# Two Mamba scan layers with routed expert layers over image tokens

A Trainium2 kernel in raw Bass, and a series of changes to it. Each change is traced through the code, then its result is given.

Each of two layers runs a selective scan (`mamba`), a router, a set of experts and a combine step. `mamba` handles NT = 24 tiles of T = 384 columns in pairs: TensorE projects into PSUM banks, ScalarE evaluates SiLU, the softplus pieces and the decays, VectorE runs `times_b` and `scan`, and GpSimd multiplies by C and forms part of the driven input. The SP queue stores `bc` and `dw` to DRAM and loads them back spread over the partitions as `cbq` and `dwq`. Buffers such as `u` and `dwq` have two slots chosen by `r`, `da` rotates through three PSUM banks, `dbu` has six slots, and `bc` and the softplus buffers exist once. Ordering between the engines comes from hand-written semaphores, and in the tile loops their counts grow with the tile index.

## The inputs

The reference program's inputs, by name, type and shape:

~~~text
x: float32 [4, 256, 24, 24]
L0_conv_global_token: float32 [1, 1, 64]
L0_conv_in_proj_w: float32 [256, 64]
L0_conv_conv_w: float32 [128, 4]
L0_conv_conv_b: float32 [128]
L0_conv_x_proj_w: float32 [36, 128]
L0_conv_dt_proj_w: float32 [128, 4]
L0_conv_dt_proj_b: float32 [128]
L0_conv_A_log: float32 [128, 16]
L0_conv_D: float32 [128]
L0_conv_out_proj_w: float32 [64, 128]
L0_ffn_gate_w: float32 [8, 256]
L0_ffn_w1: float32 [8, 1024, 256]
L0_ffn_w2: float32 [8, 256, 1024]
L1_conv_global_token: float32 [1, 1, 64]
L1_conv_in_proj_w: float32 [256, 64]
L1_conv_conv_w: float32 [128, 4]
L1_conv_conv_b: float32 [128]
L1_conv_x_proj_w: float32 [36, 128]
L1_conv_dt_proj_w: float32 [128, 4]
L1_conv_dt_proj_b: float32 [128]
L1_conv_A_log: float32 [128, 16]
L1_conv_D: float32 [128]
L1_conv_out_proj_w: float32 [64, 128]
L1_ffn_gate_w: float32 [8, 256]
L1_ffn_w13_weight: float32 [8, 1024, 256]
L1_ffn_w2_weight: float32 [8, 256, 512]
~~~

## The kernel

This version passes the check below. Parts that the changes do not touch are left out, as marked.

~~~python
from contextlib import ExitStack, contextmanager
import concourse.bass as bass
from concourse import mybir
F32 = mybir.dt.float32
BF16 = mybir.dt.bfloat16
U32 = mybir.dt.uint32
ALU = mybir.AluOpType
ACT = mybir.ActivationFunctionType
AX = mybir.AxisListType.X
P = 128
BATCH, SIDE = 4, 24
PIX = SIDE * SIDE
TOK = BATCH * PIX
ROWS = 4
PT = ROWS * SIDE
T = 4 * PT
NT = TOK // PT
TPB = PIX // PT
N = 16
TAPS = 4
E = 8
Q = 4
QW = P // Q
QR = Q + 1
DA_RING = 3
PAD = 2
IMG = PAD + 2 * PIX
EXP_LN, SILU = "natural_log_exp_and_others", "silu_and_others"
PACK = {}
# ... lines 30 to 34 left out
PACKW = _at
@contextmanager
def semaphores(nc):
    made = []
    def new(name):
        made.append(nc.alloc_semaphore(name))
        return made[-1]
# ... lines 42 to 44 left out
def wait(eng, sem, count):
    if isinstance(count, int) and count <= 0:
        return
    eng.wait_ge(sem, count)
def tile_pairs(eng, body):
    body(0)
    with eng.Fori(1, NT // 2 - 1) as p:
        body(p)
    body(NT // 2 - 1)
class Norm:
    def __init__(self, nc, m, L, ctx, new, eps, bank, ready, tok=None):
# ... lines 56 to 60 left out
        self.sq = ctx.enter_context(nc.sbuf_tensor(f"{L}_sq", [P, 2, 2, self.W], F32))
        self.rs = ctx.enter_context(nc.sbuf_tensor(f"{L}_rs", [P, 3, self.W], F32))
        self.steps = self.NB + 2
    def block_of(self, q):
        W = self.W
# ... lines 66 to 69 left out
    def rows(self, v):
        return v.rearrange("p (h w) -> p h w", w=self.IN)
# ... lines 72 to 112 left out
    def scalar(self, act, q):
# ... lines 114 to 120 left out
        if 0 < q <= self.NB:
            b = q - 1
            act.wait_ge(sem["var"], b + 1)
            wait(act, sem["norm"], b - 2)
            nc.scalar.activation(rs[:, b % 3, :], self.var_ps(b), ACT.Ln, bias=self.eps).then_inc(sem["ln"], 1)
            act.wait_ge(sem["ln"], b + 1)
            nc.scalar.activation(rs[:, b % 3, :], rs[:, b % 3, :], ACT.Exp, scale=-0.5).then_inc(sem["rstd"], 1)
def layer_norm(nc, m, L, eps, tok=None, loads=(), x_in=None, settled=()):
    def ready(eng, q):
        if x_in and q % 2 == 0:
            eng.wait_ge(x_in[q // 2], 16)
    with ExitStack() as ctx:
        norm = Norm(nc, m, L, ctx, ctx.enter_context(semaphores(nc)), eps, 0, ready, tok)
        block = ctx.enter_context(nc.Block())
        @block.sync
        def _(sp):
            for dst, src, s in loads:
                sp.dma_start(dst, src).then_inc(s, 16)
            for s in settled:
                sp.wait_ge(s, 16)
        @block.tensor
        def _(pe):
            for q in range(norm.steps):
                norm.tensor(pe, q)
        @block.vector
        def _(dve):
            norm.vector_heads(dve)
            for q in range(norm.steps):
                norm.vector(dve, q)
        @block.scalar
        def _(act):
            nc.scalar.preload_act_table_set(EXP_LN)
            for q in range(norm.steps):
                norm.scalar(act, q)
def softplus_heads(nc, act, sem, s, ps, bias, k):
    def absolute():
        nc.scalar.activation(s["a"], ps, ACT.Abs, bias=bias).then_inc(sem["abs"], 1)
    def relu():
        nc.scalar.activation(s["r"], ps, ACT.Relu, bias=bias).then_inc(sem["relu"], 1)
    def decayed():
        act.wait_ge(sem["abs"], k + 1)
        nc.scalar.activation(s["e"], s["a"], ACT.Exp, scale=-1.0).then_inc(sem["e"], 1)
    def plus_one():
        act.wait_ge(sem["e"], k + 1)
        nc.scalar.activation(s["f"], s["e"], ACT.Identity, bias=1.0).then_inc(sem["f"], 1)
    def minus_one():
        act.wait_ge(sem["f"], k + 1)
        nc.scalar.activation(s["g"], s["f"], ACT.Identity, bias=-1.0).then_inc(sem["g"], 1)
    def log():
        act.wait_ge(sem["f"], k + 1)
        nc.scalar.activation(s["l"], s["f"], ACT.Ln).then_inc(sem["l"], 1)
    return absolute, relu, decayed, plus_one, minus_one, log
def mamba(nc, m, L, wp):
    X, Xn, ps, ident, same = m["X"], m["Xn"], m["ps"], m["ident"], m["same"]
    def par(name, rows=P):
        a, b = PACK[name]
        return wp[0:rows, a:b]
# ... lines 178 to 180 left out
    FOLDS = ((0, 1, 0), (1, 1, 1), (2, 0, 0), (3, 0, 1), (4, 0, 2))
    with ExitStack() as ctx:
        new = ctx.enter_context(semaphores(nc))
        def sb(name, shape, dt=F32):
            return ctx.enter_context(nc.sbuf_tensor(f"{L}_{name}", shape, dt))
        sem = {k: new(f"{L}_{k}") for k in
               ("u_in z_in u zs bc dt_in bc_out abs relu e f g l lost dt dt_out w b dbu dbu_p da scan carry hc y yz out "
                "res").split()}
        tsem = {k: new(f"{L}_tok_{k}") for k in ("abs", "relu", "e", "f", "g", "l", "sum", "w")}
        s_tok, s_fold, s_negA = new(f"{L}_tok"), new(f"{L}_fold"), new(f"{L}_negA")
        s_cb_row = [new(f"{L}_cb_stored{r}") for r in range(2)]
        s_dw_row = [new(f"{L}_dw_stored{r}") for r in range(2)]
        s_cb = [new(f"{L}_cb_spread{r}") for r in range(2)]
        s_dw = [new(f"{L}_dw_spread{r}") for r in range(2)]
        fold = sb("fold", [P, 5, P])
        diagD = sb("diagD", [P, P])
        negA = sb("negA", [P, 2, N])
        w_dt = sb("w_dt", [P, P])
        carry = sb("carry", [P, 2, N])
        tok = sb("tok", [P, 16])
        ln_one = sb("ln_one", [P, 2])
        u = sb("u", [P, 2, T])
        zs = sb("zs", [P, 2, T])
        sp = {k: sb("sp_" + k, [P, T]) for k in "arefgl"}
        bc = sb("bc", [P, T])
        dw = sb("dw", [P, 2, T])
        cbq = sb("cbq", [P, 2, QR, T])
# ... lines 208 to 214 left out
        def bank(k, w=T):
            return ps[:, k, 0:w]
        def da(r, c):
            return bank((r * N + c) % DA_RING)
        def b_ps(r, k):
            return bank(3 + (r + k) % 2)
# ... lines 221 to 225 left out
        def spread(v):
            return v.unsqueeze(1).to_broadcast([P, 2, T])
        block = ctx.enter_context(nc.Block())
        @block.tensor
        def _(pe):
            def u_in(t, img, which):
                if 0 in which:
                    wait(pe, sem["w"], t)
                    wait(pe, sem["dt_out"], t)
                for k in which:
                    g, j, back = FOLDS[k]
                    mm = nc.tensor.matmul(ua_ps[:, j * (T // 2):(j + 1) * (T // 2)], fold[:, g, :],
                                          column(t, img, back), start=(k in (0, 2)), stop=(k in (1, 4)))
                if 4 in which:
                    mm.then_inc(sem["u_in"], 1)
            def z_in(t, img):
                for j in range(2):
                    mm = nc.tensor.matmul(zb_ps[:, j * (T // 2):(j + 1) * (T // 2)], w_z[:, j, :],
                                          column(t, img, 0), start=True, stop=True)
                mm.then_inc(sem["z_in"], 1)
            def project_bc(t, r):
                pe.wait_ge(sem["u"], t + 1)
                nc.tensor.matmul(zb_ps[0:Q * QR, :], par("bc"), u[:, r, :], start=True, stop=True).then_inc(sem["bc"], 1)
            def project_dt(t, r):
                pe.wait_ge(sem["u"], t + 1)
                nc.tensor.matmul(ua_ps, w_dt[:], u[:, r, :], start=True, stop=True).then_inc(sem["dt_in"], 1)
            def add_relu(t):
                pe.wait_ge(sem["relu"], t + 1)
                nc.tensor.matmul(ua_ps, ident[:], sp["r"][:], start=True, stop=False)
            def add_log(t):
                pe.wait_ge(sem["l"], t + 1)
                nc.tensor.matmul(ua_ps, ident[:], sp["l"][:], start=False, stop=False)
                pe.wait_ge(sem["lost"], t + 1)
                nc.tensor.matmul(ua_ps, ident[:], sp["a"][:], start=False, stop=True).then_inc(sem["dt"], 1)
            def spread_b(t, r, k):
                wait(pe, sem["dbu"], 6 * t + 2 * k - 2)
                nc.tensor.matmul(b_ps(r, k), w_b[:, k, :], u[:, r, :], start=True, stop=True).then_inc(sem["b"], 1)
            def skip(t, r):
                wait(pe, sem["yz"], t)
                nc.tensor.matmul(y_ps, diagD[:], u[:, r, :], start=True, stop=False)
            def sum_y(t, r, k):
                pe.wait_ge(sem["hc"], 8 * t + 2 * k + 2)
                for g in range(Q):
                    mm = nc.tensor.matmul(y_ps[g * QW:(g + 1) * QW, :], same[:, 0:QW], hc[:, (k % 2) * Q + g, :],
                                          start=False, stop=(k == Q - 1))
                mm.then_inc(sem["y"], 1)
            def project_out(t):
                pe.wait_ge(sem["yz"], t + 1)
                for j in range(2):
                    mm = nc.tensor.matmul(zb_ps[:, 0:T // 2], w_out[:, j, :], js(yz[:])[:, j, :],
                                          start=(j == 0), stop=(j == 1))
                mm.then_inc(sem["out"], 1)
            nc.tensor.matmul(bank(0, P), par("xdt", 4), par("dtw", 4), start=True, stop=True).then_inc(s_tok, 1)
            pe.wait_ge(s_fold, 2)
            nc.tensor.matmul(bank(1, 1), fold[:, 0, :], par("tok"), start=True, stop=True).then_inc(s_tok, 1)
            u_in(0, 0, range(5))
            z_in(0, 0)
            pe.wait_ge(s_tok, 4)
            project_dt(0, 0)
            pe.wait_ge(sem["zs"], 1)
            project_bc(0, 0)
            nc.tensor.matmul(bank(4, 1), w_dt[:], tok[:, 0:1], start=True, stop=True).then_inc(s_tok, 1)
            for k in range(Q):
                nc.tensor.matmul(ps[:, 5, k:k + 1], w_b[:, k, :], tok[:, 0:1], start=True, stop=True)
# ... lines 290 to 292 left out
            project_dt(1, 1)
            pe.wait_ge(sem["bc_out"], 1)
            project_bc(1, 1)
            spread_b(0, 0, 0)
            pe.wait_ge(tsem["w"], 1)
            mm = nc.tensor.matmul(ps[:, 5, Q:2 * Q], same[:, 0:P], tok[:, 12:16], start=True, stop=True)
            mm.then_inc(s_tok, 1)
            spread_b(0, 0, 1)
            pe.wait_ge(s_tok, 7)
            def tile(t, r, img1, img2, more):
                first = isinstance(t, int) and t == 0
                if more:
                    add_relu(t + 1)
                    add_log(t + 1)
                if not first:
                    sum_y(t - 1, 1 - r, Q - 1)
                spread_b(t, r, 2)
                if more == 2:
                    u_in(t + 2, img2, (0, 1))
                if not first:
                    if more:
                        pe.wait_ge(sem["bc_out"], t + 2)
                    else:
                        pe.wait_ge(sem["zs"], t + 1)
                    project_out(t - 1)
                skip(t, r)
                if more == 2:
                    u_in(t + 2, img2, (2, 3, 4))
                sum_y(t, r, 0)
                if more:
                    spread_b(t + 1, 1 - r, 0)
                    wait(pe, sem["bc_out"], t + 2)
                    wait(pe, sem["res"], t)
                    z_in(t + 1, img1)
                sum_y(t, r, 1)
                if more:
                    spread_b(t + 1, 1 - r, 1)
                if more == 2:
                    project_dt(t + 2, r)
                    pe.wait_ge(sem["zs"], t + 2)
                    project_bc(t + 2, r)
                sum_y(t, r, 2)
            def pair(p):
                last = isinstance(p, int) and p == NT // 2 - 1
                tile(2 * p, 0, p // (TPB // 2), (p + 1) // (TPB // 2), 1 if last else 2)
                tile(2 * p + 1, 1, (p + 1) // (TPB // 2), (p + 1) // (TPB // 2), 0 if last else 2)
            tile_pairs(pe, pair)
            sum_y(NT - 1, 1, Q - 1)
            pe.wait_ge(sem["res"], NT - 1)
            project_out(NT - 1)
        @block.scalar
        def _(act):
            heads = {k: v[:] for k, v in sp.items()}
            def silu_u(t, r):
                act.wait_ge(sem["u_in"], t + 1)
                nc.scalar.activation(js(u[:, r, :]), ua_ps.rearrange("p (j s) -> p j s", j=2), ACT.Silu,
                                     bias=par("conv_b")).then_inc(sem["u"], 1)
            def silu_z(t, r):
                act.wait_ge(sem["z_in"], t + 1)
                wait(act, sem["yz"], t - 1)
                nc.scalar.activation(js(zs[:, r, :]), zb_ps.rearrange("p (j s) -> p j s", j=2), ACT.Silu
                                     ).then_inc(sem["zs"], 1)
            def take_bc(t, before):
                act.wait_ge(sem["bc"], t + 1)
                for s, count in before:
                    wait(act, s, count)
                nc.scalar.copy(bc[0:Q * QR, :], zb_ps[0:Q * QR, :]).then_inc(sem["bc_out"], 1)
            def take_dt(t, before):
                act.wait_ge(sem["dt"], t + 1)
                for s, count in before:
                    wait(act, s, count)
                nc.scalar.activation(dw[:, 0, :], ua_ps, ACT.Identity, bias=ln_one[:, 1:2]).then_inc(sem["dt_out"], 1)
            def steps(t):
                return softplus_heads(nc, act, sem, heads, ua_ps, par("dt_b"), t)
            def dt_head(t):
                act.wait_ge(sem["dt_in"], t + 1)
                wait(act, sem["dt"], t)
                steps(t)[0]()
                steps(t)[1]()
            def decay(t, r, p, c):
                at = r * N + c
                if c == 0:
                    act.wait_ge(s_dw[r], 64 * (p + 1))
                if at < DA_RING:
                    wait(act, sem["scan"], 2 * N * p + (-1, 0, -2)[at])
                else:
                    act.wait_ge(sem["scan"], 2 * N * p + at - DA_RING + 1)
                nc.scalar.activation(da(r, c), dwq[:, r, c % Q, 0, :], ACT.Exp, scale=negA[:, 0, c:c + 1]
                                     ).then_inc(sem["da"], 1)
            nc.scalar.preload_act_table_set(EXP_LN)
            nc.scalar.activation(negA[:, 1, :], par("A"), ACT.Exp).then_inc(s_negA, 1)
            act.wait_ge(s_negA, 1)
            nc.scalar.mul(negA[:, 0, :], negA[:, 1, :], -1.0).then_inc(s_negA, 1)
            nc.scalar.activation(ln_one[:, 0:1], m["ones"][:, 0:1], ACT.Ln).then_inc(s_negA, 1)
            act.wait_ge(s_negA, 3)
            nc.scalar.mul(ln_one[:, 1:2], ln_one[:, 0:1], -1.0).then_inc(s_negA, 1)
            act.wait_ge(s_tok, 2)
            nc.scalar.copy(w_dt[:], bank(0, P)).then_inc(s_tok, 1)
            nc.scalar.preload_act_table_set(SILU)
            nc.scalar.activation(tok[:, 0:1], bank(1, 1), ACT.Silu, bias=par("conv_b")).then_inc(s_tok, 1)
            silu_u(0, 0)
            silu_z(0, 0)
            nc.scalar.preload_act_table_set(EXP_LN)
            dt_head(0)
            for step in steps(0)[2:]:
                step()
            take_bc(0, ())
            act.wait_ge(s_tok, 5)
            of_tok = softplus_heads(nc, act, tsem, {k: tok[:, 2 + q:3 + q] for q, k in enumerate("arefgl")},
                                    bank(4, 1), par("dt_b"), 0)
            act.wait_ge(s_negA, 4)
            take_dt(0, ())
            for step in of_tok:
                step()
            nc.scalar.preload_act_table_set(SILU)
            silu_u(1, 1)
            nc.scalar.preload_act_table_set(EXP_LN)
            dt_head(1)
            for step in steps(1)[2:]:
                step()
            take_bc(1, [(s_cb_row[0], 16)])
            act.wait_ge(s_negA, 4)
            def tile(t, r, p, more):
                for c in range(N):
                    decay(t, r, p, c)
                    if c == 1 and more:
                        take_dt(t + 1, [(s_dw_row[r], 16 * (p + 1))])
                    if more != 2:
                        if c == 9 and more:
                            nc.scalar.preload_act_table_set(SILU)
                            silu_z(t + 1, 1 - r)
                            nc.scalar.preload_act_table_set(EXP_LN)
                        continue
                    if c == 9:
                        nc.scalar.preload_act_table_set(SILU)
                        silu_u(t + 2, r)
                        silu_z(t + 1, 1 - r)
                        nc.scalar.preload_act_table_set(EXP_LN)
                    if c == 12:
                        dt_head(t + 2)
                    if c == 13:
                        steps(t + 2)[2]()
                        take_bc(t + 2, [(s_cb_row[1 - r], 16 * (p + 1 + r))])
                    if c == 14:
                        steps(t + 2)[3]()
                    if c == 15:
                        steps(t + 2)[4]()
                        steps(t + 2)[5]()
            def pair(p):
                last = isinstance(p, int) and p == NT // 2 - 1
                tile(2 * p, 0, p, 1 if last else 2)
                tile(2 * p + 1, 1, p, 0 if last else 2)
            tile_pairs(act, pair)
        @block.vector
        def _(dve):
            def times_b(t, r, p, k, i):
                dve.wait_ge(sem["b"], 3 * t + k + 1)
                if k == 0 and i == 0:
                    dve.wait_ge(s_dw[r], 64 * (p + 1))
                q = 2 * k + i
                if q >= 3:
                    dve.wait_ge(sem["scan"], t * N + 2 * q - 4)
                else:
                    wait(dve, sem["scan"], (t - 1) * N + 2 * q + 8)
                at = 2 * (q % 3)
                nc.vector.tensor_tensor(dbu[:, at:at + 2, :], dwq[:, r, 2 * i:2 * i + 2, 1, :], spread(b_ps(r, k)),
                                        ALU.mult).then_inc(sem["dbu"], 1)
            def scan(t, c, slot):
                k, g = c // Q, c % Q
                dve.wait_ge(sem["da"], t * N + c + 1)
                if k < Q - 1:
                    dve.wait_ge(sem["dbu"], 6 * t + c // 2 + 1)
                else:
                    dve.wait_ge(sem["dbu_p"], 2 * t + g // 2 + 1)
                wait(dve, sem["hc"], 8 * (t - 1) + c // 2 + 1)
                first = h[:, c, T - 1:T] if slot is None else carry[:, slot, c:c + 1] if isinstance(slot, int) \
                    else carry[:, bass.ds(slot, 1), c:c + 1].rearrange("p a n -> p (a n)")
                nc.vector.tensor_tensor_scan(h[:, c, :], da(t % 2 if isinstance(t, int) else int(slot is None), c),
                                             dbu[:, c % 6, :] if k < Q - 1 else dbp[:, g, :], first, ALU.mult, ALU.add
                                             ).then_inc(sem["scan"], 1)
            def times_u(t, r, before):
                dve.wait_ge(sem["dt_out"], t + 1)
                for s, count in before:
                    wait(dve, s, count)
                nc.vector.scalar_tensor_tensor(out=dw[:, 1, :], in0=ua_ps, scalar=ln_one[:, 1:2], in1=u[:, r, :],
                                               op0=ALU.add, op1=ALU.mult).then_inc(sem["w"], 1)
            def gate(t, r):
                dve.wait_ge(sem["y"], Q * t + Q)
                dve.wait_ge(sem["zs"], t + 1)
                wait(dve, sem["out"], t)
                nc.vector.tensor_tensor(yz[:], zs[:, r, :], y_ps, ALU.mult).then_inc(sem["yz"], 1)
            def residual(t):
                dve.wait_ge(sem["out"], t + 1)
                x = X[:, :, bass.ds(t * PT, PT)].rearrange("p i (h w) -> p i h w", w=SIDE)
                nc.vector.tensor_tensor(x, x, zb_ps[:, 0:T // 2].rearrange("p (h i w) -> p i h w", i=2, w=SIDE), ALU.add
                                        ).then_inc(sem["res"], 1)
            nc.vector.tensor_tensor(fold[:].rearrange("p g d -> p (g d)"), par("in_u"), par("taps"), ALU.mult
                                    ).then_inc(s_fold, 1)
            nc.vector.tensor_scalar(diagD[:], ident[:], par("D"), None, ALU.mult).then_inc(s_fold, 1)
            times_u(0, 0, ())
            dve.wait_ge(s_tok, 6)
            nc.vector.tensor_tensor(carry[:, 1, :].rearrange("p (k g) -> p k g", k=Q),
                                    m["ones"][:, 0:N].rearrange("p (k g) -> p k g", k=Q),
                                    ps[:, 5, 0:Q].unsqueeze(2).to_broadcast([P, Q, Q]), ALU.mult).then_inc(sem["carry"], 1)
            dve.wait_ge(sem["carry"], 1)
            nc.vector.tensor_tensor(carry[:, 0, :].rearrange("p (k g) -> p k g", k=Q),
                                    carry[:, 1, :].rearrange("p (k g) -> p k g", k=Q),
                                    ps[:, 5, Q:2 * Q].unsqueeze(1).to_broadcast([P, Q, Q]), ALU.mult).then_inc(s_tok, 1)
            times_b(0, 0, 0, 0, 0)
            dve.wait_ge(s_tok, 7)
            def tile(t, r, p, slot, last):
                for j in range(N // 2):
                    k, i = (j + 1) // 2, (j + 1) % 2
                    if k < Q - 1:
                        times_b(t, r, p, k, i)
                    elif j == N // 2 - 1 and not last:
                        times_b(t + 1, 1 - r, p + r, 0, 0)
                    scan(t, 2 * j, slot)
                    scan(t, 2 * j + 1, slot)
                    if j == 1 and not last:
                        times_u(t + 1, 1 - r, [(s_dw_row[r], 16 * (p + 1))])
                    if not (isinstance(t, int) and t == 0):
                        if j == 2:
                            gate(t - 1, 1 - r)
                        if j == 3:
                            residual(t - 1)
            def pair(p):
                tile(2 * p, 0, p, (p % (TPB // 2) + 1) // 2, False)
                last = isinstance(p, int) and p == NT // 2 - 1
                tile(2 * p + 1, 1, p, None, last)
                if not last:
                    dve.wait_ge(sem["scan"], (2 * p + 2) * N)
                    nc.vector.tensor_copy(carry[:, 1, :], h[:, :, T - 1]).then_inc(sem["carry"], 1)
                    dve.wait_ge(sem["carry"], p + 2)
            tile_pairs(dve, pair)
            gate(NT - 1, 1)
            residual(NT - 1)
        @block.gpsimd
        def _(pool):
            def lost(t):
                pool.wait_ge(sem["g"], t + 1)
                nc.gpsimd.tensor_tensor(sp["a"][:], sp["e"][:], sp["g"][:], ALU.subtract).then_inc(sem["lost"], 1)
            def times_c(t, r, p, j):
                k = j // 2
                if j == 0:
                    pool.wait_ge(s_cb[r], 64 * (p + 1))
                if j % 2 == 0:
                    wait(pool, sem["y"], Q * t + k - 1)
                pool.wait_ge(sem["scan"], t * N + 2 * j + 2)
                nc.gpsimd.tensor_tensor(hc[:, 2 * j % 8:2 * j % 8 + 2, :], h[:, 2 * j:2 * j + 2, :],
                                        spread(cbq[:, r, k, :]), ALU.mult).then_inc(sem["hc"], 1)
            def times_b(t, r, p, i):
                if i == 0:
                    pool.wait_ge(s_cb[r], 64 * (p + 1))
                    pool.wait_ge(s_dw[r], 64 * (p + 1))
                    wait(pool, sem["scan"], t * N)
                nc.gpsimd.tensor_tensor(dbp[:, 2 * i:2 * i + 2, :], dwq[:, r, 2 * i:2 * i + 2, 1, :],
                                        spread(cbq[:, r, Q, :]), ALU.mult).then_inc(sem["dbu_p"], 1)
            lost(0)
            q = {k: tok[:, 2 + i:3 + i] for i, k in enumerate("arefgl")}
            pool.wait_ge(tsem["g"], 1)
            nc.gpsimd.tensor_tensor(q["a"], q["e"], q["g"], ALU.subtract).then_inc(tsem["sum"], 1)
            pool.wait_ge(tsem["l"], 1)
            pool.wait_ge(s_negA, 4)
            nc.gpsimd.tensor_tensor(tok[:, 10:11], q["l"], ln_one[:, 1:2], ALU.add).then_inc(tsem["sum"], 1)
            pool.wait_ge(tsem["sum"], 2)
            nc.gpsimd.tensor_tensor(q["e"], q["a"], tok[:, 10:11], ALU.add).then_inc(tsem["sum"], 1)
            pool.wait_ge(tsem["relu"], 1)
            pool.wait_ge(tsem["sum"], 3)
            nc.gpsimd.tensor_tensor(tok[:, 8:9], q["e"], q["r"], ALU.add).then_inc(tsem["sum"], 1)
            pool.wait_ge(tsem["sum"], 4)
            nc.gpsimd.tensor_tensor(tok[:, 9:10], tok[:, 8:9], tok[:, 0:1], ALU.mult).then_inc(tsem["sum"], 1)
            pool.wait_ge(tsem["sum"], 5)
            nc.gpsimd.tensor_tensor(tok[:, 12:16], tok[:, 9:10].to_broadcast([P, Q]), same[:, P:P + Q], ALU.mult
                                    ).then_inc(tsem["w"], 1)
            def tile(t, r, p, last):
                if not last:
                    lost(t + 1)
                for j in range(N // 2):
                    times_c(t, r, p, j)
                    if j in (1, 2):
                        times_b(t, r, p, j - 1)
            def pair(p):
                tile(2 * p, 0, p, False)
                tile(2 * p + 1, 1, p, isinstance(p, int) and p == NT // 2 - 1)
            tile_pairs(pool, pair)
        @block.sync
        def _(sp_):
            def count(v):
                return v if isinstance(v, int) else sp_.to_reg(v)
            def send(t, r, p):
                gone, there = count(64 * p), count(16 * (p + 1))
                bc_out, dt_out, w = count(t + 1), count(t + 1), count(t + 1)
                decayed, driven, mixed, driven_p = count((t - 1) * N), count((t - 1) * 6), count((t - 1) * 8), count((t - 1) * 2)
                sp_.wait_ge(sem["bc_out"], bc_out)
                wait(sp_, s_cb[r], gone)
                sp_.dma_start(cb_rows[r].rearrange("n (k t) -> (n k) t", t=T), bc[0:Q * QR, :]).then_inc(s_cb_row[r], 16)
                sp_.wait_ge(sem["dt_out"], dt_out)
                sp_.wait_ge(sem["w"], w)
                wait(sp_, s_dw[r], gone)
                sp_.dma_start(dw_rows[r], dw[:].rearrange("p x t -> p (x t)")).then_inc(s_dw_row[r], 16)
                sp_.wait_ge(s_dw_row[r], there)
                wait(sp_, sem["da"], decayed)
                wait(sp_, sem["dbu"], driven)
                wait(sp_, sem["dbu_p"], driven_p)
                for n in range(Q):
                    sp_.dma_start(dwq[n * QW:(n + 1) * QW, r].rearrange("p g x t -> p g (x t)"),
                                  dw_rows[r].rearrange("(g d) t -> d g t", g=Q)).then_inc(s_dw[r], 16)
                sp_.wait_ge(s_cb_row[r], there)
                wait(sp_, sem["hc"], mixed)
                for n in range(Q):
                    sp_.dma_start(cbq[n * QW:(n + 1) * QW, r].rearrange("p k t -> p (k t)"),
                                  cb_rows[r, n].unsqueeze(0).to_broadcast([QW, QR * T])).then_inc(s_cb[r], 16)
            def pair(p):
                send(2 * p, 0, p)
                send(2 * p + 1, 1, p)
            tile_pairs(sp_, pair)
TS = 128
KT = (2 * TOK + E * (TS - 1)) // TS
NQ = TOK // P
D = 256
KD = (KT + 1) // 2
# ... lines 615 to 621 left out
def route(nc, m, L, gate, grouped):
# ... lines 623 to 625 left out
    with ExitStack() as ctx:
        new = ctx.enter_context(semaphores(nc))
        def sb(name, shape, dt=F32):
            return ctx.enter_context(nc.sbuf_tensor(f"{L}_{name}", shape, dt))
# ... lines 630 to 658 left out
        def _(pe):
            for q in range(NQ):
                b = 1 + q % 4
                wait(pe, sem["rows_d"] if q % 2 else sem["rows_a"], (q - 4) // 2 + 1 if q >= 4 else 0)
                for i in range(2):
                    mm = nc.tensor.matmul(ps[:, b, i * (P + E):(i + 1) * (P + E)], Xn[:, q, i, :], gate[:, i, :],
                                          start=True, stop=True)
                mm.then_inc(sem["turned"], 1)
            pe.wait_ge(sem["marks"], 1)
            nc.tensor.matmul(ps[:, 5, 0:NQ * E], m["tri"][:], ma[:].rearrange(flat), start=True, stop=False)
            nc.tensor.matmul(ps[:, 5, 0:NQ * E], m["ones"][:], mp[:].rearrange(flat), start=False, stop=True)
            nc.tensor.matmul(ps[:, 6, 0:E], m["ones"][:], cnt[:, 3, :], start=True, stop=True).then_inc(sem["rank"], 1)
            pe.wait_ge(sem["match"], 1)
            for c in range(2 * NQ):
                mm = nc.tensor.matmul(ps[:, 7, 0:2 * KT], at_p[:, c, :], who[:, c].rearrange("p a k -> p (a k)"),
                                      start=(c == 0), stop=(c == 2 * NQ - 1))
            mm.then_inc(sem["map"], 1)
        @block.scalar
        def _(act):
            for q in range(0, NQ, 2):
                act.wait_ge(sem["turned"], q + 1)
                nc.scalar.copy(lg2[:, :, q, :], made(q)[:, :, P:P + E])
                nc.scalar.copy(rows[:, q, :].rearrange("p (i t) -> p i t", i=2), made(q)[:, :, 0:P]
                               ).then_inc(sem["rows_a"], 1)
            act.wait_ge(sem["ask_e"], 1)
            if grouped:
                nc.scalar.activation(sc[:], sc[:], ACT.Exp).then_inc(sem["expo"], 1)
            else:
                nc.scalar.activation(one[:, 1, :], one[:, 0, :], ACT.Exp).then_inc(sem["expo"], 1)
        @block.vector
        def _(dve):
# ... lines 690 to 748 left out
            K = TOK // TS
# ... lines 750 to 778 left out
            nc.vector.tensor_tensor(who[:, :, 0, :], at_k[:], iota[:, 1:C2 + 1].unsqueeze(2).to_broadcast([P, C2, KT]), ALU.mult)
            nc.vector.tensor_scalar(who[:, :, 1, :], at_k[:], m["row"][:], None, ALU.mult).then_inc(sem["match"], 1)
            dve.wait_ge(sem["map"], 1)
            link(nc.vector.tensor_copy(back[:, 3, :], ps[:, 7, KT:2 * KT]))
# ... lines 783 to 793 left out
        def _(sp):
            G = 6
            for q in range(0, NQ, G):
                sp.wait_ge(sem["rows_a"], (q + G) // 2)
                sp.wait_ge(sem["rows_d"], (q + G) // 2)
                sp.dma_start(m["tok_rows"][q * P:(q + G) * P, :].rearrange("(q p) d -> p q d", p=P), rows[:, q:q + G, :]
                             ).then_inc(s_sent, 16)
            sp.wait_ge(s_sent, 16 * (NQ // G))
def experts(nc, m, L, w1, w2, loaded, F, gated):
    ps, ident = m["ps"], m["ident"]
    FB = F // P
    HB = FB // 2 if gated else FB
    BF = 4
    NBH = FB // BF
    NBK = 2 * NBH
    AB = 1 if gated else NBH
    with ExitStack() as ctx:
        new = ctx.enter_context(semaphores(nc))
        def sb(name, shape, dt=F32):
            return ctx.enter_context(nc.sbuf_tensor(f"{L}_{name}", shape, dt))
# ... lines 814 to 839 left out
        @block.gpsimd
        def _(pool):
            def carry_wait(name, step, r):
                nc.gpsimd.tensor_tensor(done[name][:, step, r:r + 1], m["ones"][:, 0:1], m["ones"][:, 1:2], ALU.mult)
            def index(name, k, r):
                copy, n = rows_of[name], tiles(k)
                src = m[name][:, bass.ds(2 * k, n)]
                carry_wait(name, 0, r)
                nc.gpsimd.tensor_copy(copy[:, r, 0:n], src).then_inc(sem[name], 1)
                pool.wait_ge(sem[name], k + 1)
                carry_wait(name, 1, r)
                return [bass.IndirectOffsetOnAxis(ap=copy[:, r, h:h + 1], axis=0) for h in range(n)]
            def load(k, r):
                wait(pool, sem["turned"], k - 1)
                for h, rows in enumerate(index("take", k, r)):
                    nc.gpsimd.indirect_dma_start(out=xr[:, r, h, :], out_offset=None, in_=m["tok_rows"], in_offset=rows).then_inc(s_x[r], 16)
            def store(k, r):
                pool.wait_ge(sem["yev"], k + 1)
                for h, rows in enumerate(index("give", k, r)):
                    nc.gpsimd.indirect_dma_start(out=m["ys"], out_offset=rows, in_=yt[:, r, h, :],
                                                 in_offset=None).then_inc(s_y[r], 16)
            load(0, 0)
            load(1, 1)
            with pool.Fori(0, (KD - 3) // 2) as p:
                for r in range(2):
                    load(2 * p + r + 2, r)
                    store(2 * p + r, r)
            for k in range(2 * ((KD - 3) // 2), KD):
                if k + 2 < KD:
                    load(k + 2, k % 2)
                store(k, k % 2)
            for r in range(2):
                pool.wait_ge(s_y[r], 16 * sum(tiles(k) for k in range(r, KD, 2)))
# ... lines 873 to 918 left out
        def _(act):
            def body(k, r):
                wait(act, sem["out"], k - 1)
                for h in range(tiles(k)):
                    for b in range(AB):
                        act.wait_ge(sem["hid"], k * NBK + h * NBH + b + 1)
                        dst = (gl if gated else hT)[:, r, h, BF * b:BF * (b + 1), :].rearrange("p b t -> p (b t)")
                        nc.scalar.activation(dst, ps[:, h * NBH + b, :], ACT.Silu if gated else ACT.Gelu
                                             ).then_inc(sem["act"], 1)
            loop(act, body)
# ... lines 929 to 967 left out
LATE_P, LATE_D, LATE_A = 0, 1, 2
def combine(nc, m, L, out=None, then=None):
    X, ps = m["X"], m["ps"]
    NB, G = 4, 6
    with ExitStack() as ctx:
        new = ctx.enter_context(semaphores(nc))
        got = ctx.enter_context(nc.sbuf_tensor(f"{L}_got", [P, NB, 2, D], F32))
        mix = ctx.enter_context(nc.sbuf_tensor(f"{L}_mix", [P, NB, 2, D], F32))
# ... lines 976 to 990 left out
        def _(sp):
            for dst, src, s in loads:
                sp.dma_start(dst, src).then_inc(s, 16)
            ys = m["ys"][0:2 * TOK, :].rearrange("(s q p) d -> q p s d", s=2, p=P)
            for q in range(NQ):
                wait(sp, sem["mixed"], q - NB + 1)
                sp.dma_start(got[:, q % NB, :, :], ys[q]).then_inc(s_got[q % NB], 16)
            if out is not None:
                for q in range(0, NQ, G):
                    sp.wait_ge(sem["added"], q + G)
                    sp.dma_start(out[:, :, q * P:(q + G) * P], X[:, :, q * P:(q + G) * P]).then_inc(s_out, 16)
                sp.wait_ge(s_out, 16 * (NQ // G))
        @block.scalar
        def _(act):
            if norm:
                nc.scalar.preload_act_table_set(EXP_LN)
            for q in range(NQ + 1):
                if q < NQ:
                    act.wait_ge(s_got[q % NB], 16 * (q // NB + 1))
                    wait(act, sem["mixed"], q - NB + 1)
                    nc.scalar.activation(mix[:, q % NB, 0, :], got[:, q % NB, 0, :], ACT.Copy,
                                         scale=m["p01"][:, 0, q:q + 1]).then_inc(sem["scaled"], 1)
                for n in after(q, LATE_A):
                    norm.scalar(act, n)
        @block.vector
        def _(dve):
            if norm:
                norm.vector_heads(dve)
            for q in range(NQ + 1):
                if q < NQ:
                    dve.wait_ge(sem["scaled"], q + 1)
                    wait(dve, sem["turned"], q - NB + 1)
                    nc.vector.scalar_tensor_tensor(out=mix[:, q % NB, 1, :], in0=got[:, q % NB, 1, :],
                                                   scalar=m["p01"][:, 1, q:q + 1], in1=mix[:, q % NB, 0, :],
                                                   op0=ALU.mult, op1=ALU.add).then_inc(sem["mixed"], 1)
                if q > 0:
                    b = q - 1
                    dve.wait_ge(sem["turned"], b + 1)
                    x = X[:, :, b * P:(b + 1) * P]
                    nc.vector.tensor_tensor(x, x, ps[:, b % 4, 0:D].rearrange("p (i t) -> p i t", i=2), ALU.add
                                            ).then_inc(sem["added"], 1)
                for n in after(q, LATE_D):
                    norm.vector(dve, n)
        @block.tensor
        def _(pe):
            for q in range(NQ + 1):
                if q < NQ:
                    pe.wait_ge(sem["mixed"], q + 1)
                    wait(pe, sem["added"], q - 3)
                    for i in range(2):
                        mm = nc.tensor.transpose(ps[:, q % 4, i * P:(i + 1) * P], mix[:, q % NB, 1, i * P:(i + 1) * P],
                                                 m["ident"][:])
                    mm.then_inc(sem["turned"], 1)
                for n in after(q, LATE_P):
                    norm.tensor(pe, n)
def program(nc, inputs, out):
    with ExitStack() as ctx:
        def sb(name, shape, dt=F32):
            return ctx.enter_context(nc.sbuf_tensor(name, shape, dt))
        m = {
            "ps": ctx.enter_context(nc.psum_tensor("ps", [P, 8, 512], F32)),
# ... lines 1052 to 1065 left out
            "tok_rows": nc.dram_tensor("tok_rows", (TOK, D), F32, kind="Internal").ap(),
            "cb_rows": nc.dram_tensor("cb_rows", (2, Q, QR * T), F32, kind="Internal").ap(),
            "dw_rows": nc.dram_tensor("dw_rows", (2, P, 2 * T), F32, kind="Internal").ap(),
            "ys": nc.dram_tensor("results", (2 * TOK + KT * TS, D), F32, kind="Internal").ap(),
        }
        gates = sb("gates", [P, 2, 2, P + E])
        s_const = {k: ctx.enter_context(nc.semaphore(f"const_{k}")) for k in
                   "ident same tri iota gate0 gate1 row spare".split()}
        s_x = [ctx.enter_context(nc.semaphore(f"x{k}")) for k in range(BATCH)]
        s_pack = [ctx.enter_context(nc.semaphore(f"pack{k}")) for k in range(2)]
        s_one = ctx.enter_context(nc.semaphore("one"))
        with nc.Block() as block:
            @block.vector
            def _(eng):
                nc.vector.memset(m["ones"][:], 1.0).then_inc(s_one, 1)
                nc.vector.memset(m["ones_c"][:], 1.0 / 256).then_inc(s_one, 1)
        a, b = PACK["tok"]
        stack = ExitStack()
        wp = stack.enter_context(nc.sbuf_tensor("L0_wp", [P, PACKW], F32))
# ... lines 1085 to 1092 left out
        for layer, gated in enumerate((False, True)):
            mamba(nc, m, f"L{layer}", wp)
            stack.close()
            F = 1024
            HB = F // P // (2 if gated else 1)
            with semaphores(nc) as new, nc.sbuf_tensor(f"L{layer}_w1", [P, E, 2, F], F32) as w1, \
                    nc.sbuf_tensor(f"L{layer}_w2", [P, E, HB, D], F32) as w2:
# ... lines 1100 to 1105 left out
            if layer == 0:
                wp = stack.enter_context(nc.sbuf_tensor("L1_wp", [P, PACKW], F32))
# ... lines 1108 to 1110 left out
def pack(np, g):
# ... lines 1112 to 1115 left out
    for k, taps in enumerate(((2, 3), (0, 1), (3, None), (1, 2), (None, 0))):
        for j, tap in enumerate(taps):
            if tap is not None:
                put("in_u", in_t[:, :P], 64 * j, P * k)
                put("taps", np.tile(g("conv_w")[:, tap], (64, 1)), 64 * j, P * k)
# ... lines 1121 to 1134 left out
def host_arrays(np, inputs):
# ... lines 1136 to 1140 left out
    arrays["same"] = np.concatenate([np.tile(np.eye(QW), (Q, Q)), np.repeat(np.eye(Q), QW, 0)], 1).astype(np.float32)
    arrays["tri"] = np.triu(np.ones((P, P), np.float32), 1)
    arrays["iota"] = np.tile(np.arange(P, dtype=np.float32), (P, 1))
# ... lines 1144 to 1157 left out
def kernel(**inputs):
# ... lines 1159 to 1163 left out
    aps = {k: nc.dram_tensor(f"in_{k}", a.shape, mybir.dt.from_np(a.dtype), kind="ExternalInput").ap()
           for k, a in arrays.items()}
    out = nc.dram_tensor("out", (P, 2, TOK), F32, kind="ExternalOutput").ap()
# ... lines 1167 to 1171 left out
~~~

## The check

Each version is built for the chip and then run in the instruction-level simulator with its race detector on. The run must end, and the outputs must be finite and agree with the reference within bounds. A version can fail by a data race (a PSUM bank conflict among them), a semaphore race, a deadlock, NaN or inf, wrong values, a read of memory that it has not written, or a refusal by the build. The simulator fills memory that was never written with NaN and refuses most reads of bytes that still belong to an earlier tile.

## Change 1, to the kernel above

~~~diff
--- before.py
+++ after.py
@@ -198,7 +198,6 @@
         w_dt = sb("w_dt", [P, P])
         carry = sb("carry", [P, 2, N])
         tok = sb("tok", [P, 16])
-        ln_one = sb("ln_one", [P, 2])
         u = sb("u", [P, 2, T])
         zs = sb("zs", [P, 2, T])
         sp = {k: sb("sp_" + k, [P, T]) for k in "arefgl"}
@@ -361,7 +360,7 @@
                 act.wait_ge(sem["dt"], t + 1)
                 for s, count in before:
                     wait(act, s, count)
-                nc.scalar.activation(dw[:, 0, :], ua_ps, ACT.Identity, bias=ln_one[:, 1:2]).then_inc(sem["dt_out"], 1)
+                nc.scalar.copy(dw[:, 0, :], ua_ps).then_inc(sem["dt_out"], 1)
             def steps(t):
                 return softplus_heads(nc, act, sem, heads, ua_ps, par("dt_b"), t)
             def dt_head(t):
@@ -383,9 +382,6 @@
             nc.scalar.activation(negA[:, 1, :], par("A"), ACT.Exp).then_inc(s_negA, 1)
             act.wait_ge(s_negA, 1)
             nc.scalar.mul(negA[:, 0, :], negA[:, 1, :], -1.0).then_inc(s_negA, 1)
-            nc.scalar.activation(ln_one[:, 0:1], m["ones"][:, 0:1], ACT.Ln).then_inc(s_negA, 1)
-            act.wait_ge(s_negA, 3)
-            nc.scalar.mul(ln_one[:, 1:2], ln_one[:, 0:1], -1.0).then_inc(s_negA, 1)
             act.wait_ge(s_tok, 2)
             nc.scalar.copy(w_dt[:], bank(0, P)).then_inc(s_tok, 1)
             nc.scalar.preload_act_table_set(SILU)
@@ -400,7 +396,6 @@
             act.wait_ge(s_tok, 5)
             of_tok = softplus_heads(nc, act, tsem, {k: tok[:, 2 + q:3 + q] for q, k in enumerate("arefgl")},
                                     bank(4, 1), par("dt_b"), 0)
-            act.wait_ge(s_negA, 4)
             take_dt(0, ())
             for step in of_tok:
                 step()
@@ -411,7 +406,7 @@
             for step in steps(1)[2:]:
                 step()
             take_bc(1, [(s_cb_row[0], 16)])
-            act.wait_ge(s_negA, 4)
+            act.wait_ge(s_negA, 2)
             def tile(t, r, p, more):
                 for c in range(N):
                     decay(t, r, p, c)
@@ -474,8 +469,7 @@
                 dve.wait_ge(sem["dt_out"], t + 1)
                 for s, count in before:
                     wait(dve, s, count)
-                nc.vector.scalar_tensor_tensor(out=dw[:, 1, :], in0=ua_ps, scalar=ln_one[:, 1:2], in1=u[:, r, :],
-                                               op0=ALU.add, op1=ALU.mult).then_inc(sem["w"], 1)
+                nc.vector.tensor_tensor(dw[:, 1, :], u[:, r, :], ua_ps, ALU.mult).then_inc(sem["w"], 1)
             def gate(t, r):
                 dve.wait_ge(sem["y"], Q * t + Q)
                 dve.wait_ge(sem["zs"], t + 1)
@@ -553,16 +547,14 @@
             pool.wait_ge(tsem["g"], 1)
             nc.gpsimd.tensor_tensor(q["a"], q["e"], q["g"], ALU.subtract).then_inc(tsem["sum"], 1)
             pool.wait_ge(tsem["l"], 1)
-            pool.wait_ge(s_negA, 4)
-            nc.gpsimd.tensor_tensor(tok[:, 10:11], q["l"], ln_one[:, 1:2], ALU.add).then_inc(tsem["sum"], 1)
+            pool.wait_ge(tsem["sum"], 1)
+            nc.gpsimd.tensor_tensor(q["e"], q["a"], q["l"], ALU.add).then_inc(tsem["sum"], 1)
+            pool.wait_ge(tsem["relu"], 1)
             pool.wait_ge(tsem["sum"], 2)
-            nc.gpsimd.tensor_tensor(q["e"], q["a"], tok[:, 10:11], ALU.add).then_inc(tsem["sum"], 1)
-            pool.wait_ge(tsem["relu"], 1)
+            nc.gpsimd.tensor_tensor(tok[:, 8:9], q["e"], q["r"], ALU.add).then_inc(tsem["sum"], 1)
             pool.wait_ge(tsem["sum"], 3)
-            nc.gpsimd.tensor_tensor(tok[:, 8:9], q["e"], q["r"], ALU.add).then_inc(tsem["sum"], 1)
+            nc.gpsimd.tensor_tensor(tok[:, 9:10], tok[:, 8:9], tok[:, 0:1], ALU.mult).then_inc(tsem["sum"], 1)
             pool.wait_ge(tsem["sum"], 4)
-            nc.gpsimd.tensor_tensor(tok[:, 9:10], tok[:, 8:9], tok[:, 0:1], ALU.mult).then_inc(tsem["sum"], 1)
-            pool.wait_ge(tsem["sum"], 5)
             nc.gpsimd.tensor_tensor(tok[:, 12:16], tok[:, 9:10].to_broadcast([P, Q]), same[:, P:P + Q], ALU.mult
                                     ).then_inc(tsem["w"], 1)
             def tile(t, r, p, last):
~~~

The change deletes `ln_one`, so that `take_dt` becomes a copy, `times_u` a plain product and the Pool's token sum one step shorter, with the `s_negA` and `tsem["sum"]` counts renumbered. Two things are to be checked: whether the softplus built from `ACT.Ln` stays within the bounds without the `ln_one` term, and whether the renumbered `tsem["sum"]` waits order every dependent access to `tok`.

`ln_one[:, 1:2]` holds minus the engine's own `ACT.Ln` of 1.0, and the true logarithm of one is 0. Without it `ua_ps` still sums relu, the logarithm of `f` = 1 + `e`, and `lost`, which is `e` minus `g`: the whole softplus. The deleted term was one constant, which corrected the table's fit error at the input 1.0. The Trainium skill's page on ScalarE activation LUTs says every table is fitted to a ULP budget, so errors of that kind stood at other inputs in the kernel above too, and it passed.

On Pool, `q["a"]` waits for `tsem["g"]`, so ScalarE has finished with `e`, and makes `tsem["sum"]` 1. The write of `q["e"]` waits for 1, after that read of `e`, and makes 2. `tok[:, 8:9]` waits for 2 and makes 3, `tok[:, 9:10]` waits for 3 and makes 4, and `tok[:, 12:16]` waits for 4.

`s_negA` now gets two increments, and `act.wait_ge(s_negA, 2)` stands before the first `decay`. Every read follows its producer.

Verdict: it passes the check.

Result: the version passed the check.

## Change 2, on top of change 1

~~~diff
--- before.py
+++ after.py
@@ -427,12 +427,12 @@
                         dt_head(t + 2)
                     if c == 13:
                         steps(t + 2)[2]()
-                        take_bc(t + 2, [(s_cb_row[1 - r], 16 * (p + 1 + r))])
+                        take_bc(t + 2, [(s_cb_row[1 - r], 16 * (p + 1))])
                     if c == 14:
                         steps(t + 2)[3]()
+                        steps(t + 2)[5]()
                     if c == 15:
                         steps(t + 2)[4]()
-                        steps(t + 2)[5]()
             def pair(p):
                 last = isinstance(p, int) and p == NT // 2 - 1
                 tile(2 * p, 0, p, 1 if last else 2)
~~~

The change makes `take_bc(t + 2, ...)` wait for `16 * (p + 1)` on `s_cb_row[1 - r]` in both tiles of a pair, and issues the `log` step before `minus_one`. Two things are to be checked: whether `log` reads `sp["f"]` only after `plus_one` has completed it, and whether for either `r` that count covers the store of tile `t + 1` out of `bc`.

`plus_one` increments `sem["f"]` once per tile, and `log` begins with `act.wait_ge(sem["f"], k + 1)`. For k = t + 2 that count comes from this tile's own `plus_one`, issued one line earlier at `c == 14`. `minus_one` only reads `sp["f"]`, so swapping the two leaves the first place sound.

`bc` is one buffer. `send` stores it under `s_cb_row[0]` for even tiles and `s_cb_row[1]` for odd ones, adding 16 per store. With r = 0, tile t + 1 = 2p + 1 is store p + 1 on row 1, and `16 * (p + 1)` covers it.

With r = 1, tile t + 1 = 2p + 2 is sent with p + 1, so its store is number p + 2 on row 0 and ends at 16(p + 2). For p = 0 that is 32, while the wait asks for 16, which the store of tile 2p already supplied. The other wait in `take_bc`, on `sem["bc"]`, follows a TensorE projection and not the DMA. ScalarE can overwrite `bc` while that store still reads it.

Verdict: it fails with a data race.

Result: the version failed with a data race.

~~~text
RaceCondition: Single-core race (core 0)
WRITE(L0_bc) without proper synchronization with prior op READ(L0_bc) that updates L0_cb_stored0 to 32, but this WRITE only waited on L0_cb_stored0 >= 16. The prior op is SDMA packets on HWDGE queue of SP (qSPDynamicHW) engines 0,1,2,3,4,5,6,7,8,9 (#33 on engine 0).
Prior Instruction I-2365 :  SP DMACopy wait:S[L0_cb_spread0]>=R[SP_tmp_2343] out=[dt.float32@cb_rows_set:[[384, 20], [1, 384]]] in=[dt.float32@L0_bc_set:[[384, 20], [1, 384]]] queue=qSPDynamicHW mode=Copy oob_is_err=True cce_op=AluOpType.bypass single_packet=False ant_dge_precooked=True  update:S[L0_cb_stored0]+=16
Current Instruction I-901 : ACT TensorCopy wait:S[L0_cb_stored0]>=16 out=[dt.float32@L0_bc_set:[[384, 20], [1, 384]]] in=[dt.float32@ps_set+3584:[[4096, 20], [1, 384]]]  update:S[L0_bc_out]++1
~~~

## Change 3, on top of change 1

~~~diff
--- before.py
+++ after.py
@@ -463,7 +463,7 @@
                 first = h[:, c, T - 1:T] if slot is None else carry[:, slot, c:c + 1] if isinstance(slot, int) \
                     else carry[:, bass.ds(slot, 1), c:c + 1].rearrange("p a n -> p (a n)")
                 nc.vector.tensor_tensor_scan(h[:, c, :], da(t % 2 if isinstance(t, int) else int(slot is None), c),
-                                             dbu[:, c % 6, :] if k < Q - 1 else dbp[:, g, :], first, ALU.mult, ALU.add
+                                             dbu[:, g, :] if k < Q - 1 else dbp[:, g, :], first, ALU.mult, ALU.add
                                              ).then_inc(sem["scan"], 1)
             def times_u(t, r, before):
                 dve.wait_ge(sem["dt_out"], t + 1)
~~~

The change makes `scan` take its `dbu` operand from slot `g`, which is `c % Q`, where it took slot `c % 6`. Two things are to be checked: whether the slot that `scan` reads for each `c` holds what `times_b` wrote for that same `c`, and whether the `sem["scan"]` counts in `times_b` keep a slot from being overwritten before its last reader.

`times_b` numbers its products q = 2k + i, for c = 2q and 2q + 1, and writes them at `at = 2 * (q % 3)`. So c lies in slot c % 6: c = 4 and 5 in slots 4 and 5, c = 6 and 7 back in slots 0 and 1. `scan` now reads slot c % 4, which agrees for c = 0 to 3 and gives slot 0 for c = 4.

In `tile`, j = 2 means k = 1 and i = 1, so q = 3 is issued and writes slots 0 and 1. Right behind it `scan` reads slot 0 for c = 4, waiting for `6 * t + c // 2 + 1` = 6t + 3, which is q = 0, 1 and 2. The write of q = 3 makes 6t + 4. The Trainium skill's VectorE page says program order on that engine does not make a read after a write safe. Even when landed, the slot holds the product of c = 6.

The `sem["scan"]` count of q = 3 is tN + 2: it protects the scans of c = 0 and 1 and lets the write go ahead of c = 4. The scan at c = 4 reads `dbu` unsynchronised.

Verdict: it fails with a data race.

Result: the version failed with a data race.

~~~text
RaceCondition: Single-core race (core 0)
READ(L0_dbu) without proper synchronization with prior op WRITE(L0_dbu) which is DVE instruction #40, but this READ is only synchronized with DVE instructions through #36.
Prior Instruction I-1228 : DVE TensorTensor wait:S[L0_scan]>=2 out=[dt.float32@L0_dbu_set:[[2304, 128], [1, 768]]] in=[dt.float32@L0_dwq_set+1920:[[6144, 128], [768, 2], [1, 384]], dt.float32@ps_set+2048:[[4096, 128], [0, 2], [1, 384]]] op=AluOpType.mult  update:S[L0_dbu]++1
[cut]
~~~

## Change 4, to the kernel above

~~~diff
--- before.py
+++ after.py
@@ -184,7 +184,7 @@
         def sb(name, shape, dt=F32):
             return ctx.enter_context(nc.sbuf_tensor(f"{L}_{name}", shape, dt))
         sem = {k: new(f"{L}_{k}") for k in
-               ("u_in z_in u zs bc dt_in bc_out abs relu e f g l lost dt dt_out w b dbu dbu_p da scan carry hc y yz out "
+               ("u_in z_in u zs bc dt_in bc_out abs relu e f g l lost dt dt_out w b dbu dbu_p da scan carry hc skip y yz out "
                 "res").split()}
         tsem = {k: new(f"{L}_tok_{k}") for k in ("abs", "relu", "e", "f", "g", "l", "sum", "w")}
         s_tok, s_fold, s_negA = new(f"{L}_tok"), new(f"{L}_fold"), new(f"{L}_negA")
@@ -262,7 +262,8 @@
                 nc.tensor.matmul(b_ps(r, k), w_b[:, k, :], u[:, r, :], start=True, stop=True).then_inc(sem["b"], 1)
             def skip(t, r):
                 wait(pe, sem["yz"], t)
-                nc.tensor.matmul(y_ps, diagD[:], u[:, r, :], start=True, stop=False)
+                nc.tensor.matmul(y_ps, diagD[:], u[:, r, :], start=True, stop=False
+                                 ).then_inc(sem["skip"], 1)
             def sum_y(t, r, k):
                 pe.wait_ge(sem["hc"], 8 * t + 2 * k + 2)
                 for g in range(Q):
@@ -304,33 +305,33 @@
                 if more:
                     add_relu(t + 1)
                     add_log(t + 1)
+                    pe.wait_ge(sem["bc_out"], t + 2)
+                    wait(pe, sem["res"], t - 1)
+                    z_in(t + 1, img1)
                 if not first:
                     sum_y(t - 1, 1 - r, Q - 1)
+                if more == 2:
+                    u_in(t + 2, img2, range(5))
                 spread_b(t, r, 2)
-                if more == 2:
-                    u_in(t + 2, img2, (0, 1))
-                if not first:
-                    if more:
-                        pe.wait_ge(sem["bc_out"], t + 2)
-                    else:
-                        pe.wait_ge(sem["zs"], t + 1)
-                    project_out(t - 1)
                 skip(t, r)
-                if more == 2:
-                    u_in(t + 2, img2, (2, 3, 4))
                 sum_y(t, r, 0)
                 if more:
                     spread_b(t + 1, 1 - r, 0)
-                    wait(pe, sem["bc_out"], t + 2)
-                    wait(pe, sem["res"], t)
-                    z_in(t + 1, img1)
-                sum_y(t, r, 1)
-                if more:
-                    spread_b(t + 1, 1 - r, 1)
                 if more == 2:
                     project_dt(t + 2, r)
                     pe.wait_ge(sem["zs"], t + 2)
                     project_bc(t + 2, r)
+                sum_y(t, r, 1)
+                if not first:
+                    if more == 2:
+                        pe.wait_ge(sem["bc_out"], t + 3)
+                    elif more:
+                        pe.wait_ge(sem["zs"], t + 2)
+                    else:
+                        pe.wait_ge(sem["res"], t - 1)
+                    project_out(t - 1)
+                if more:
+                    spread_b(t + 1, 1 - r, 1)
                 sum_y(t, r, 2)
             def pair(p):
                 last = isinstance(p, int) and p == NT // 2 - 1
@@ -415,27 +416,24 @@
             def tile(t, r, p, more):
                 for c in range(N):
                     decay(t, r, p, c)
-                    if c == 1 and more:
+                    if c == 2 and more:
                         take_dt(t + 1, [(s_dw_row[r], 16 * (p + 1))])
+                    if c == 7 and more:
+                        nc.scalar.preload_act_table_set(SILU)
+                        silu_z(t + 1, 1 - r)
+                        if more == 2:
+                            silu_u(t + 2, r)
+                        nc.scalar.preload_act_table_set(EXP_LN)
                     if more != 2:
-                        if c == 9 and more:
-                            nc.scalar.preload_act_table_set(SILU)
-                            silu_z(t + 1, 1 - r)
-                            nc.scalar.preload_act_table_set(EXP_LN)
                         continue
-                    if c == 9:
-                        nc.scalar.preload_act_table_set(SILU)
-                        silu_u(t + 2, r)
-                        silu_z(t + 1, 1 - r)
-                        nc.scalar.preload_act_table_set(EXP_LN)
-                    if c == 12:
+                    if c == 10:
                         dt_head(t + 2)
-                    if c == 13:
+                    if c == 11:
                         steps(t + 2)[2]()
                         take_bc(t + 2, [(s_cb_row[1 - r], 16 * (p + 1 + r))])
-                    if c == 14:
+                    if c == 12:
                         steps(t + 2)[3]()
-                    if c == 15:
+                    if c == 13:
                         steps(t + 2)[4]()
                         steps(t + 2)[5]()
             def pair(p):
@@ -514,7 +512,7 @@
                     if not (isinstance(t, int) and t == 0):
                         if j == 2:
                             gate(t - 1, 1 - r)
-                        if j == 3:
+                        if j == 6:
                             residual(t - 1)
             def pair(p):
                 tile(2 * p, 0, p, (p % (TPB // 2) + 1) // 2, False)
@@ -549,6 +547,7 @@
                 nc.gpsimd.tensor_tensor(dbp[:, 2 * i:2 * i + 2, :], dwq[:, r, 2 * i:2 * i + 2, 1, :],
                                         spread(cbq[:, r, Q, :]), ALU.mult).then_inc(sem["dbu_p"], 1)
             lost(0)
+            lost(1)
             q = {k: tok[:, 2 + i:3 + i] for i, k in enumerate("arefgl")}
             pool.wait_ge(tsem["g"], 1)
             nc.gpsimd.tensor_tensor(q["a"], q["e"], q["g"], ALU.subtract).then_inc(tsem["sum"], 1)
@@ -566,15 +565,16 @@
             nc.gpsimd.tensor_tensor(tok[:, 12:16], tok[:, 9:10].to_broadcast([P, Q]), same[:, P:P + Q], ALU.mult
                                     ).then_inc(tsem["w"], 1)
             def tile(t, r, p, last):
-                if not last:
-                    lost(t + 1)
                 for j in range(N // 2):
                     times_c(t, r, p, j)
                     if j in (1, 2):
                         times_b(t, r, p, j - 1)
+                    if j == 6 and not last:
+                        lost(t + 2)
             def pair(p):
-                tile(2 * p, 0, p, False)
-                tile(2 * p + 1, 1, p, isinstance(p, int) and p == NT // 2 - 1)
+                last = isinstance(p, int) and p == NT // 2 - 1
+                tile(2 * p, 0, p, last)
+                tile(2 * p + 1, 1, p, last)
             tile_pairs(pool, pair)
         @block.sync
         def _(sp_):
~~~

The change reorders each tile's work on all four compute engines, moving `u_in`, `z_in`, `project_out`, `residual` and `lost`, and makes `skip` increment a new semaphore. Two things are to be checked: whether `z_in`, `project_bc` and `project_out` each write `zb_ps` only after its previous contents are read, and whether `silu_u(t + 2, r)` writes `u[:, r, :]` only after all tile `t` readers finish.

`z_in(t + 1, img1)` waits for `sem["bc_out"]` at t + 2 and `sem["res"]` at t - 1, so `take_bc(t + 1)` and `residual(t - 2)` have read `zb_ps`. `project_bc(t + 2, r)` waits for `sem["zs"]` at t + 2, after `silu_z(t + 1)`. `project_out(t - 1)` waits for `sem["bc_out"]` at t + 3, or in the last two tiles for `sem["zs"]` at t + 2 or `sem["res"]` at t - 1. Each names the reader of the previous contents, so the first place holds.

On TensorE all of `u_in(t + 2, img2, range(5))` now precedes `spread_b(t, r, 2)` and `skip(t, r)`, which both read `u[:, r, :]`. `sem["u_in"]` reaches t + 3 with the matmul for k = 4, before either read.

`silu_u(t + 2, r)` waits for that count alone. `silu_z` before it waits for `sem["yz"]` at t, a count `skip(t, r)` itself waits for. The decay at c = 7 waits for scans through c = 4, which, with `times_u(t + 1)` queued ahead of c = 4, need nothing from TensorE past `add_log(t + 1)`. ScalarE can overwrite `u[:, r, :]` while `skip` still reads it.

Verdict: it fails with a data race.

Result: the version failed with a data race.

~~~text
RaceCondition: Single-core race (core 0)
WRITE(L0_u) without proper synchronization with prior op READ(L0_u) which is PE instruction #73, but this WRITE is only synchronized with PE instructions through #71.
Prior Instruction I-358 :  PE Matmult out=[dt.float32@ps_set+2560:[[4096, 128], [1, 384]]] in=[dt.float32@L0_u_set:[[768, 128], [1, 384]], dt.float32@L0_diagD_set:[[128, 128], [1, 128]]] start_tensor_calc=True stop_tensor_calc=False tile_size=(128, 128) tile_position=(0, 0)  update:S[L0_skip]++1
Current Instruction I-824 : ACT Activation wait:S[L0_u_in]>=3 out=[dt.float32@L0_u_set:[[768, 128], [1, 2], [2, 192]]] in=[dt.float32@ps_set+3072:[[4096, 128], [1, 384]], dt.float32@L0_wp_set+2324:[[2600, 128], [1, 1]], 1, 0] func=ActivationFunctionType.Silu  update:S[L0_u]++1
~~~

## Change 5, on top of change 1

~~~diff
--- before.py
+++ after.py
@@ -167,7 +167,6 @@
         act.wait_ge(sem["f"], k + 1)
         nc.scalar.activation(s["g"], s["f"], ACT.Identity, bias=-1.0).then_inc(sem["g"], 1)
     def log():
-        act.wait_ge(sem["f"], k + 1)
         nc.scalar.activation(s["l"], s["f"], ACT.Ln).then_inc(sem["l"], 1)
     return absolute, relu, decayed, plus_one, minus_one, log
 def mamba(nc, m, L, wp):
~~~

The change removes the wait on `sem["f"]` from `log` in `softplus_heads`, leaving the `ACT.Ln` activation and its increment of `sem["l"]`. Two things are to be checked: whether in every call sequence an earlier ScalarE wait guarantees that `s["f"]` is complete when `log` reads it, and whether `log` writes `s["l"]` only after the previous tile's `add_log` has read it.

`softplus_heads` returns `absolute, relu, decayed, plus_one, minus_one, log`, and `minus_one` begins with `act.wait_ge(sem["f"], k + 1)`. The loops over `steps(0)[2:]`, `steps(1)[2:]` and `of_tok` call `minus_one` directly before `log` with the same k. Inside `tile`, `c == 15` runs `steps(t + 2)[4]()` and then `steps(t + 2)[5]()`. The Trainium skill's PSUM page says ScalarE's queue is strict FIFO and that an increment attached to an engine instruction fires on its completion. So `log` is behind a wait that proves `plus_one` has written `s["f"]`, and `minus_one` only reads that buffer.

`sp["l"]` is read by the first matmul of a tile's `add_log`. The second increments `sem["dt"]`, and matmuls complete in program order. `dt_head(t)` holds `wait(act, sem["dt"], t)`, which counts the t tiles 0 to t - 1, and ScalarE issues it ahead of that tile's `log`: at `c == 12` against `c == 15` in the loop. Tile 0 has no predecessor, and the token path writes its own column of `tok` once. Both accesses stay ordered.

Verdict: it passes the check.

Result: the version passed the check.
